# First version of the whole kernel: two pre-norm residual graph blocks, the second ending in a windowed LSTM sweep, with hand-written semaphores on all five engines

A Trainium2 kernel in raw Bass, reviewed for correctness before it was run.

## The reference

~~~python
import numpy as np
import jax
import jax.numpy as jnp
def _softmax(x, axis=-1):
    return jax.nn.softmax(x, axis=axis)
def _gelu(x):
    return jax.nn.gelu(x, approximate=True)
def _silu(x):
    return jax.nn.silu(x)
def _sigmoid(x):
    return jax.nn.sigmoid(x)
def _layernorm(x, axis=-1, eps=1e-05):
    m = jnp.mean(x, axis=axis, keepdims=True)
    v = jnp.var(x, axis=axis, keepdims=True)
    return (x - m) / jnp.sqrt(v + eps)
def _scatter_add(tgt, idx, src, axis=0):
    return tgt.at[idx].add(src)
def _segment_sum(src, seg, n):
    return jax.ops.segment_sum(src, seg, n)
kernel_name = 'mk_adj_preln_d2_adj_r2_984c3d'
def setup_inputs(seed: int=0):
    np.random.seed(seed)
    _w = jnp.asarray
    def _rec_inputs():
        import jax
        import jax.numpy as jnp
        _gk = jax.random.key(seed)
        x = -0.0003929 + 0.9999 * jax.random.normal(jax.random.fold_in(_gk, 1), (32, 256, 128), jnp.float32)
        _a = jax.random.bernoulli(jax.random.fold_in(_gk, 2), 0.03125, (256, 256))
        _a = jnp.logical_or(_a, jnp.swapaxes(_a, -1, -2))
        _a = jnp.logical_or(_a, jnp.eye(256, dtype=bool))
        _af = _a.astype(jnp.float32)
        _af = _af * jax.random.uniform(jax.random.fold_in(_gk, 3), (256, 256), jnp.float32, 0.05, 1)
        adj = _af
        return (x, adj)
    x, adj = _rec_inputs()
    def _L0_gnn_setup():
        import jax, jax.numpy as jnp
        import numpy as np
        EPS = 1e-05
        def _batchnorm(x, gamma, beta):
            mu = jnp.mean(x, axis=0)
            var = jnp.var(x, axis=0)
            return (x - mu) * jax.lax.rsqrt(var + EPS) * gamma + beta
        key = jax.random.key(seed)
        ks = jax.random.split(key, 4)
        b, n, d, h, o = (32, 1024, 128, 256, 128)
        features = jax.random.normal(ks[0], (b, n, d), dtype=jnp.float32)
        A = jax.random.uniform(ks[1], (n, n), dtype=jnp.float32)
        lim1 = float(np.sqrt(6.0 / (d + h)))
        W1 = jax.random.uniform(ks[2], (h, d), minval=-lim1, maxval=lim1, dtype=jnp.float32)
        b1 = jnp.zeros((h,), jnp.float32)
        lim2 = float(np.sqrt(6.0 / (h + o)))
        W2 = jax.random.uniform(ks[3], (o, h), minval=-lim2, maxval=lim2, dtype=jnp.float32)
        b2 = jnp.zeros((o,), jnp.float32)
        g1 = jnp.ones((h,), jnp.float32)
        be1 = jnp.zeros((h,), jnp.float32)
        g2 = jnp.ones((o,), jnp.float32)
        be2 = jnp.zeros((o,), jnp.float32)
        return {'features': features, 'A': A, 'W1': W1, 'b1': b1, 'g1': g1, 'be1': be1, 'W2': W2, 'b2': b2, 'g2': g2, 'be2': be2}
    _L0_gnn_all = _L0_gnn_setup()
    _L0_gnn_in = {k: v for k, v in _L0_gnn_all.items() if k in ('W1', 'b1', 'g1', 'be1', 'W2', 'b2', 'g2', 'be2')}
    del _L0_gnn_all
    def _L1_gnn_setup():
        import jax, jax.numpy as jnp
        import numpy as np
        B, T, D, H = (64, 1024, 128, 128)
        MAX_SKIP = 4
        def _lstm_last(Wih, Whh, bih, bhh, xs):
            N, _, Hd = xs.shape
            bias = bih + bhh
            def step(carry, x_t):
                h, c = carry
                g = x_t @ Wih.T + h @ Whh.T + bias
                i, f, gg, o = jnp.split(g, 4, axis=-1)
                c = jax.nn.sigmoid(f) * c + jax.nn.sigmoid(i) * jnp.tanh(gg)
                h = jax.nn.sigmoid(o) * jnp.tanh(c)
                return ((h, c), None)
            init = (jnp.zeros((N, Hd), xs.dtype), jnp.zeros((N, Hd), xs.dtype))
            (h_last, _), _ = jax.lax.scan(step, init, jnp.swapaxes(xs, 0, 1))
            return h_last
        key = jax.random.key(seed)
        ks = jax.random.split(key, 8)
        s = 0.05
        x = jax.random.normal(ks[0], (B, T, D), jnp.float32)
        adj = jax.random.uniform(ks[1], (T, T), jnp.float32) / T
        Wg0 = jax.random.normal(ks[2], (D, H), jnp.float32) * s
        bg0 = jnp.zeros((H,), jnp.float32)
        Wg1 = jax.random.normal(ks[3], (H, H), jnp.float32) * s
        bg1 = jnp.zeros((H,), jnp.float32)
        Wih = jax.random.normal(ks[4], (MAX_SKIP, 4 * H, H), jnp.float32) * s
        Whh = jax.random.normal(ks[5], (MAX_SKIP, 4 * H, H), jnp.float32) * s
        bih = jax.random.normal(ks[6], (MAX_SKIP, 4 * H), jnp.float32) * s
        bhh = jax.random.normal(ks[7], (MAX_SKIP, 4 * H), jnp.float32) * s
        return dict(x=x, adj=adj, Wg0=Wg0, bg0=bg0, Wg1=Wg1, bg1=bg1, Wih=Wih, Whh=Whh, bih=bih, bhh=bhh)
    _L1_gnn_all = _L1_gnn_setup()
    _L1_gnn_in = {k: v for k, v in _L1_gnn_all.items() if k in ('Wg0', 'bg0', 'Wg1', 'bg1', 'Wih', 'Whh', 'bih', 'bhh')}
    del _L1_gnn_all
    return {'x': x, 'adj': adj, 'L0_gnn_W1': _L0_gnn_in['W1'], 'L0_gnn_b1': _L0_gnn_in['b1'], 'L0_gnn_g1': _L0_gnn_in['g1'], 'L0_gnn_be1': _L0_gnn_in['be1'], 'L0_gnn_W2': _L0_gnn_in['W2'], 'L0_gnn_b2': _L0_gnn_in['b2'], 'L0_gnn_g2': _L0_gnn_in['g2'], 'L0_gnn_be2': _L0_gnn_in['be2'], 'L1_gnn_Wg0': _L1_gnn_in['Wg0'], 'L1_gnn_bg0': _L1_gnn_in['bg0'], 'L1_gnn_Wg1': _L1_gnn_in['Wg1'], 'L1_gnn_bg1': _L1_gnn_in['bg1'], 'L1_gnn_Wih': _L1_gnn_in['Wih'], 'L1_gnn_Whh': _L1_gnn_in['Whh'], 'L1_gnn_bih': _L1_gnn_in['bih'], 'L1_gnn_bhh': _L1_gnn_in['bhh']}
def reference(x, adj, L0_gnn_W1, L0_gnn_b1, L0_gnn_g1, L0_gnn_be1, L0_gnn_W2, L0_gnn_b2, L0_gnn_g2, L0_gnn_be2, L1_gnn_Wg0, L1_gnn_bg0, L1_gnn_Wg1, L1_gnn_bg1, L1_gnn_Wih, L1_gnn_Whh, L1_gnn_bih, L1_gnn_bhh):
    import jax
    import jax.numpy as jnp
    def _L0_gnn_ref(features, A, W1, b1, g1, be1, W2, b2, g2, be2):
        import jax, jax.numpy as jnp
        import numpy as np
        EPS = 1e-05
        def _batchnorm(x, gamma, beta):
            mu = jnp.mean(x, axis=0)
            var = jnp.var(x, axis=0)
            return (x - mu) * jax.lax.rsqrt(var + EPS) * gamma + beta
        b, n, d = features.shape
        A_norm = A + jnp.eye(n, dtype=A.dtype)
        deg = jnp.sum(A_norm, axis=0) + jnp.sum(A_norm, axis=1) - jnp.diagonal(A_norm)
        dinv = jax.lax.rsqrt(deg)
        A_hat = A_norm * dinv[:, None] * dinv[None, :]
        agg = jnp.einsum('nm,bmd->bnd', A_hat, features)
        x = agg.reshape(-1, d)
        h = jax.nn.relu(_batchnorm(x @ W1.T + b1, g1, be1))
        out = h @ W2.T + b2
        out = _batchnorm(out, g2, be2)
        return out.reshape(b, n, -1)
    def _L1_gnn_ref(x, adj, Wg0, bg0, Wg1, bg1, Wih, Whh, bih, bhh):
        import jax, jax.numpy as jnp
        import numpy as np
        B, T, D, H = (64, 1024, 128, 128)
        MAX_SKIP = 4
        def _lstm_last(Wih, Whh, bih, bhh, xs):
            N, _, Hd = xs.shape
            bias = bih + bhh
            def step(carry, x_t):
                h, c = carry
                g = x_t @ Wih.T + h @ Whh.T + bias
                i, f, gg, o = jnp.split(g, 4, axis=-1)
                c = jax.nn.sigmoid(f) * c + jax.nn.sigmoid(i) * jnp.tanh(gg)
                h = jax.nn.sigmoid(o) * jnp.tanh(c)
                return ((h, c), None)
            init = (jnp.zeros((N, Hd), xs.dtype), jnp.zeros((N, Hd), xs.dtype))
            (h_last, _), _ = jax.lax.scan(step, init, jnp.swapaxes(xs, 0, 1))
            return h_last
        h = jax.nn.relu(jnp.einsum('ts,bsh->bth', adj, x @ Wg0 + bg0))
        h = jax.nn.relu(jnp.einsum('ts,bsh->bth', adj, h @ Wg1 + bg1))
        Bv, Tv, Hd = h.shape
        for p in range(1, MAX_SKIP + 1):
            nw = Tv // p
            wins = h[:, :nw * p, :].reshape(Bv * nw, p, Hd)
            last = _lstm_last(Wih[p - 1], Whh[p - 1], bih[p - 1], bhh[p - 1], wins)
            idx = jnp.arange(nw) * p + (p - 1)
            h = h.at[:, idx, :].set(last.reshape(Bv, nw, Hd))
        return h
    h = jnp.maximum(_layernorm(x, axis=-1), 0.0)
    x = x + _L0_gnn_ref(h, adj, L0_gnn_W1, L0_gnn_b1, L0_gnn_g1, L0_gnn_be1, L0_gnn_W2, L0_gnn_b2, L0_gnn_g2, L0_gnn_be2)
    h = jnp.maximum(_layernorm(x, axis=-1), 0.0)
    x = x + _L1_gnn_ref(h, adj, L1_gnn_Wg0, L1_gnn_bg0, L1_gnn_Wg1, L1_gnn_bg1, L1_gnn_Wih, L1_gnn_Whh, L1_gnn_bih, L1_gnn_bhh)
    return x
_drawn_inputs = setup_inputs
def setup_inputs(seed=0):
    import zlib
    import numpy as np
    out = dict(_drawn_inputs(seed))
    spreads = {'L0_gnn_b1': (0.0, 0.8),
     'L0_gnn_g1': (1.0, 0.2),
     'L0_gnn_be1': (0.0, 0.1),
     'L0_gnn_b2': (0.0, 0.8),
     'L0_gnn_g2': (1.0, 0.2),
     'L0_gnn_be2': (0.0, 0.1),
     'L1_gnn_bg0': (0.0, 0.1),
     'L1_gnn_bg1': (0.0, 0.381)}
    factors = {'L1_gnn_Whh': 8.0, 'L1_gnn_bih': 4.329, 'L1_gnn_bhh': 4.322}
    for name, (base, spread) in spreads.items():
        noise = np.random.default_rng([zlib.crc32(name.encode()), seed]).standard_normal(out[name].shape)
        drawn = base * np.exp(spread * noise) if base else spread * noise
        out[name] = jnp.asarray(drawn.astype(out[name].dtype))
    for name, factor in factors.items():
        out[name] = (out[name] * factor).astype(out[name].dtype)
    return out
~~~

## The kernel

A first version; none has passed the check yet.

The kernel keeps `x` resident in SBUF. It runs the normalised-adjacency graph layer with two batch norms, adds the residual, then runs the two-layer graph convolution and the skip LSTM for window lengths 1 to 4. Most products after the aggregations are split into a float32r head and tail and taken as three fast matmuls, to stay near fp32 accuracy. Batches go in groups of four. PSUM banks and scratch buffers alternate by `k`, hardware loops carry the trips, and every hand-over is a counted semaphore. LSTM state is held time-major, then summed, transposed back to rows and added to the residual before the store.

~~~python
import concourse.bass as bass
from concourse import mybir
from contextlib import ExitStack
F32 = mybir.dt.float32
F32R = mybir.dt.float32r
ALU = mybir.AluOpType
ACT = mybir.ActivationFunctionType
AX = mybir.AxisListType
P = 128
KIB = 1024
def gnn_lstm_kernel(nc, x, adj, W1, b1, g1, be1, W2, b2, g2, be2,
                    Wg0, bg0, Wg1, bg1, Wih, Whh, bih, bhh, out):
    B, N, D = x.shape
    TT = N // P
    HH = W1.shape[0] // P
    GB = 4
    NG = B // GB
    GC = GB * N
    BANK = 512
    CHUNKS = NG // 2
    CB = 2 * GB
    CG = TT * CB
    SKIP = Wih.shape[0]
    GATES = Wih.shape[1] // P
    EPS = 1e-5
    R_B1, R_G1, R_BE1 = 0, HH, 2 * HH
    R_B2, R_G2, R_BE2 = 3 * HH, 3 * HH + 1, 3 * HH + 2
    R_BIH = 3 * HH + 3
    R_BHH = R_BIH + SKIP * GATES
    ROWS = R_BHH + SKIP * GATES
    ctx = ExitStack()
    with ctx:
        base = -(-nc.sbuf_base // 64) * 64
        def at(name, shape, dt, offset):
            return nc.alloc_sbuf_tensor_at(name, shape, dt, offset=base + offset)
        def np_prod(dims):
            n = 1
            for d in dims:
                n *= d
            return n
        AT_X, AT_Z, AT_Z2, AT_SCR, AT_WL, AT_SMALL = (k * KIB for k in (0, 32, 96, 128, 160, 188))
        x_row = at("x_row", [P, TT, B, D], F32, AT_X)
        z1 = at("z1", [P, HH, NG, GC], F32, AT_Z)
        h_hi = at("h_hi", [P, NG, GC], F32R, AT_Z)
        h_lo = at("h_lo", [P, NG, GC], F32R, AT_Z + 32 * KIB)
        z2 = at("z2", [P, NG, GC], F32, AT_Z2)
        agg_hi = at("agg_hi", [P, 2, GC], F32R, AT_Z2)
        agg_lo = at("agg_lo", [P, 2, GC], F32R, AT_Z2 + 8 * KIB)
        r_hi = at("r_hi", [P, 2, GC], F32R, AT_Z2 + 16 * KIB)
        r_lo = at("r_lo", [P, 2, GC], F32R, AT_Z2 + 24 * KIB)
        mid_hi = at("mid_hi", [P, 4, BANK], F32R, AT_Z2)
        mid_lo = at("mid_lo", [P, 4, BANK], F32R, AT_Z2 + 8 * KIB)
        cell = at("cell", [P, 4, BANK], F32, AT_Z2 + 16 * KIB)
        normed = at("normed", [P, 2, TT, GB, D], F32, AT_SCR)
        y_col = at("y_col", [P, 2, GC], F32, AT_SCR + 8 * KIB)
        raw_l = at("raw_l", [P, 2 * SKIP - 1, GATES, D], F32, AT_SCR + 8 * KIB)
        raw_a = at("raw_a", [P, TT, N], F32, AT_SCR + 22 * KIB)
        raw_1 = at("raw_1", [P, HH, D], F32, AT_SCR + 24 * KIB)
        raw_2 = at("raw_2", [P, HH * P], F32, AT_SCR + 25 * KIB)
        raw_g = at("raw_g", [P, 2, D], F32, AT_SCR + 26 * KIB)
        raw_bg = at("raw_bg", [P, 2, D], F32, AT_SCR + 27 * KIB)
        raw_v = at("raw_v", [ROWS, D], F32, AT_SCR + 28 * KIB)
        a_norm = at("a_norm", [P, TT, N], F32, AT_SCR + 29 * KIB)
        gate = at("gate", [P, 2, GATES, BANK], F32, AT_SCR)
        h_sum = at("h_sum", [P, 2, GC], F32, AT_SCR + 16 * KIB)
        o_row = at("o_row", [P, 2, TT, GB, D], F32, AT_SCR + 24 * KIB)
        small = {"at": AT_SMALL}
        def sb(name, shape, dt=F32):
            t = at(name, shape, dt, small["at"])
            small["at"] += -(-4 * np_prod(shape[1:]) // 32) * 32
            return t
        NMAT = 2 * SKIP - 1
        wl_hi = at("wl_hi", [P, NMAT, GATES, P], F32R, AT_WL)
        wl_lo = at("wl_lo", [P, NMAT, GATES, P], F32R, AT_WL + NMAT * 2 * KIB)
        ident = sb("ident", [P, P])
        ones = at("ones", [P, P], F32, AT_Z2 + 16 * KIB)
        adj_t = sb("adj_t", [P, TT, N])
        adj_hi = sb("adj_hi", [P, TT, N], F32R)
        adj_lo = sb("adj_lo", [P, TT, N], F32R)
        ahat_t = at("ahat_t", [P, TT, N], F32, AT_Z2 + 20 * KIB)
        w1_hi = at("w1_hi", [P, HH, P], F32R, AT_Z2 + 22 * KIB)
        w1_lo = at("w1_lo", [P, HH, P], F32R, AT_Z2 + 23 * KIB)
        w2_t = sb("w2_t", [P, HH, P])
        wg_hi = sb("wg_hi", [P, 2, P], F32R)
        wg_lo = sb("wg_lo", [P, 2, P], F32R)
        bg_r = sb("bg_r", [P, 2, P], F32R)
        bg_l = at("bg_l", [P, 2, P], F32R, AT_Z2 + 19 * KIB)
        rs_r = at("rs_r", [P, N], F32R, AT_Z2 + 17 * KIB)
        rs_l = at("rs_l", [P, N], F32R, AT_Z2 + 18 * KIB)
        rs_rows = sb("rs_rows", [P, 2, N], F32R)
        vec = sb("vec", [P, ROWS])
        lbias = sb("lbias", [P, SKIP * GATES])
        st1 = sb("st1", [P, HH, 2 * NG, 6])
        st2 = sb("st2", [P, 2 * NG, 6])
        mv = sb("mv", [P, 3, 2])
        sc_a = sb("sc_a", [P, 3])
        sh_a = sb("sh_a", [P, 3])
        tmp = sb("tmp", [P, 8, CG])
        lnst = sb("lnst", [P, CG, 6])
        rstd = sb("rstd", [P, CHUNKS, CG])
        shift = sb("shift", [P, CHUNKS, CG])
        deg = sb("deg", [P, 4, TT])
        ps = ctx.enter_context(nc.psum_tensor("ps", [P, 8, BANK], F32))
        def banks(first, count=2):
            return ps[:, first:first + count, :]
        def sem(name):
            return ctx.enter_context(nc.semaphore(name))
        ld_adj, ld_w, ld_vec, ld_bg, ld_lstm = (sem(n) for n in ("ld_adj", "ld_w", "ld_vec", "ld_bg", "ld_lstm"))
        ld_x = [sem(f"ld_x{c}") for c in range(CHUNKS)]
        x_landed = sem("x_landed")
        const_ready = sem("const_ready")
        setup_ps = sem("setup_ps")
        setup_sb = sem("setup_sb")
        wl_ps, wl_head, wl_done = sem("wl_ps"), sem("wl_head"), sem("wl_done")
        step = sem("step")
        var_ready, sd_ready = sem("var_ready"), sem("sd_ready")
        stat_ready = sem("stat_ready")
        normed_ready, agg_ps, agg_head, agg_tail = (sem(n) for n in ("normed_ready", "agg_ps", "agg_head", "agg_tail"))
        z1_ps, z1_sb = sem("z1_ps"), sem("z1_sb")
        bn1_ready, bn2_ready = sem("bn1_ready"), sem("bn2_ready")
        hid_ready, z2_ps, z2_sb = sem("hid_ready"), sem("z2_ps"), sem("z2_sb")
        y_ready, y_ps, x1_ready = sem("y_ready"), sem("y_ps"), sem("x1_ready")
        stat2_ready = sem("stat2_ready")
        normed2_ready, agg2_ps, agg2_head, agg2_tail = (sem(n) for n in ("normed2_ready", "agg2_ps", "agg2_head", "agg2_tail"))
        r_ps, r_head, r_tail = sem("r_ps"), sem("r_head"), sem("r_tail")
        u_ps, u_head, u_tail = sem("u_ps"), sem("u_head"), sem("u_tail")
        h_ps, h_head, h_tail = sem("h_ps"), sem("h_head"), sem("h_tail")
        gates_ps = sem("gates_ps")
        ig_ready, f_ready, o_ready = sem("ig_ready"), sem("f_ready"), sem("o_ready")
        c_ready, tc_ready, h_done = sem("c_ready"), sem("tc_ready"), sem("h_done")
        sum_ready, out_ps, row_ready = sem("sum_ready"), sem("out_ps"), sem("row_ready")
        out_done = [sem(f"out_done{k}") for k in range(2)]
        STEPS = []
        for w in range(1, SKIP + 1):
            count = N // w
            parts = -(-count * GB // BANK)
            for s in range(w):
                for c in range(parts):
                    STEPS.append((w, s, c * (count // parts), count // parts))
        HALF = NG // 2
        UNITS = len(STEPS) * HALF
        CARRY = sum(s > 0 for _, s, _, _ in STEPS) * HALF
        def seq(t, g, w, s, first, count):
            v = t[:, g, :].rearrange("p (t b) -> p t b", b=GB)
            lo = first * w + s
            return v[:, lo:lo + (count - 1) * w + 1:w, :]
        def steps_of_pair(half, j, n):
            unit = half * UNITS + (n * HALF + 2 * j)
            before = sum(s > 0 for _, s, _, _ in STEPS[:n])
            return unit, half * CARRY + (before * HALF + 2 * j)
        block = ctx.enter_context(nc.Block())
        @block.sync
        def _(sp):
            sp.dma_start(raw_a[:, :, :], adj.rearrange("(t p) m -> p t m", p=P)).then_inc(ld_adj, 16)
            for c in range(CHUNKS):
                for t in range(TT):
                    sp.dma_start(x_row[:, t, c * CB:(c + 1) * CB, :],
                                 x[c * CB:(c + 1) * CB, t * P:(t + 1) * P, :].rearrange("b p d -> p b d")
                                 ).then_inc(ld_x[c], 16)
            for w in range(SKIP):
                sp.dma_start(raw_l[:, w, :, :], Wih[w].rearrange("(q p) d -> p q d", p=P)).then_inc(ld_lstm, 16)
            for w in range(1, SKIP):
                sp.dma_start(raw_l[:, SKIP + w - 1, :, :], Whh[w].rearrange("(q p) d -> p q d", p=P)).then_inc(ld_lstm, 16)
            for c in range(CHUNKS):
                sp.wait_ge(ld_x[c], 16 * TT)
                sp.sem_inc(x_landed, 1)
            for k in range(2):
                sp.sem_inc(out_done[k], 16 * TT)
            with sp.Fori(0, CHUNKS) as i:
                for k in range(2):
                    sp.wait_ge(row_ready, 2 + 2 * i + k + 1)
                    for t in range(TT):
                        sp.dma_start(out[bass.ds(i * CB + k * GB, GB), t * P:(t + 1) * P, :].rearrange("b p d -> p b d"),
                                     o_row[:, k, t, :, :]).then_inc(out_done[k], 16)
            for k in range(2):
                sp.wait_ge(out_done[k], 16 * TT * (CHUNKS + 1))
        @block.gpsimd
        def _(pool):
            pool.dma_start(raw_1[:, :, :], W1.rearrange("(k p) d -> p k d", p=P)).then_inc(ld_w, 16)
            pool.dma_start(raw_2[:, :], W2).then_inc(ld_w, 16)
            pool.dma_start(raw_g[:, 0, :], Wg0).then_inc(ld_w, 16)
            pool.dma_start(raw_g[:, 1, :], Wg1).then_inc(ld_w, 16)
            for row, v in ((R_B1, b1), (R_G1, g1), (R_BE1, be1)):
                pool.dma_start(raw_v[row:row + HH, :], v.rearrange("(k p) -> k p", p=P)).then_inc(ld_vec, 16)
            for row, v in ((R_B2, b2), (R_G2, g2), (R_BE2, be2)):
                pool.dma_start(raw_v[row:row + 1, :], v.rearrange("(k p) -> k p", p=P)).then_inc(ld_vec, 16)
            for row, v in ((R_BIH, bih), (R_BHH, bhh)):
                pool.dma_start(raw_v[row:row + SKIP * GATES, :], v.rearrange("w (q p) -> (w q) p", p=P)).then_inc(ld_vec, 16)
            pool.memset(ident[:, :], 0.0).then_inc(const_ready, 1)
            pool.wait_ge(const_ready, 1)
            pool.affine_select(out=ident[:, :], in_=ident[:, :], compare_op=ALU.not_equal, fill=1.0,
                               base=0, pattern=[[-1, P]], channel_multiplier=1).then_inc(const_ready, 1)
            pool.memset(ones[:, :], 1.0).then_inc(const_ready, 1)
            pool.memset(rs_rows[:, :, :].bitcast(F32), 0.0).then_inc(const_ready, 1)
            pool.memset(raw_bg[:, :, :], 0.0).then_inc(const_ready, 1)
            pool.wait_ge(const_ready, 5)
            for q in (0, 32, 64):
                for layer, v in ((0, bg0), (1, bg1)):
                    pool.dma_start(raw_bg[q:q + 1, layer, :], v.rearrange("(k p) -> k p", p=P)).then_inc(ld_bg, 16)
            with pool.Fori(0, 2) as half:
                with pool.Fori(0, 2) as j:
                    for k in range(2):
                        unit, _ = steps_of_pair(half, j, len(STEPS) - 1)
                        pool.wait_ge(h_done, 2 + unit + k + 1)
                        pool.wait_ge(out_ps, half * HALF + 2 * j + k + 1)
                        g = half * HALF + 2 * j + k
                        pool.tensor_tensor(h_sum[:, k, :].rearrange("p (b t) -> p b t", b=GB),
                                           h_hi[:, g, :].bitcast(F32).rearrange("p (t b) -> p b t", b=GB),
                                           h_lo[:, g, :].bitcast(F32).rearrange("p (t b) -> p b t", b=GB),
                                           ALU.add).then_inc(sum_ready, 1)
        @block.tensor
        def _(pe):
            def three(dst, w_hi, w_lo, m_hi, m_lo, start, stop):
                pe.matmul(dst, w_hi, m_hi, start=start, stop=False, skip_group_check=True)
                pe.matmul(dst, w_hi, m_lo, start=False, stop=False, skip_group_check=True)
                return pe.matmul(dst, w_lo, m_hi, start=False, stop=stop, skip_group_check=True)
            pe.sem_inc(y_ps, 2)
            pe.sem_inc(out_ps, 2)
            pe.wait_ge(const_ready, 5)
            pe.wait_ge(ld_adj, 16)
            for m in range(TT):
                for n in range(TT):
                    last = pe.transpose(ps[:, 0, m * N + n * P:m * N + (n + 1) * P],
                                        raw_a[:, n, m * P:(m + 1) * P], ident[:, :])
            last.then_inc(setup_ps, 1)
            pe.wait_ge(ld_w, 64)
            for k in range(HH):
                pe.transpose(ps[:, 1, k * P:(k + 1) * P], raw_1[:, k, :], ident[:, :])
                last = pe.transpose(ps[:, 1, (HH + k) * P:(HH + k + 1) * P], raw_2[:, k * P:(k + 1) * P], ident[:, :])
            last.then_inc(setup_ps, 1)
            pe.wait_ge(ld_vec, 16 * 8)
            pe.transpose(ps[:, 2, 0:ROWS], raw_v[:, :], ident[0:ROWS, 0:ROWS]).then_inc(setup_ps, 1)
            pe.wait_ge(setup_sb, 1)
            for m in range(TT):
                last = pe.matmul(ps[:, 3, 0:N], ones[:, :], adj_t[:, m, :], start=m == 0, stop=m == TT - 1)
            last.then_inc(setup_ps, 1)
            pe.wait_ge(setup_sb, 2)
            for m in range(TT):
                for n in range(TT):
                    last = pe.transpose(ps[:, 4, m * N + n * P:m * N + (n + 1) * P],
                                        a_norm[:, n, m * P:(m + 1) * P], ident[:, :])
            last.then_inc(setup_ps, 1)
            pe.wait_ge(setup_sb, 3)
            with pe.Fori(0, CHUNKS) as i:
                for k in range(2):
                    pe.wait_ge(normed_ready, 2 * i + k + 1)
                    pe.wait_ge(agg_tail, 2 * i + k + 1)
                    for b in range(GB):
                        for m in range(TT):
                            last = pe.matmul(ps[:, 2 * k + b // 2, (b % 2) * N:(b % 2 + 1) * N],
                                             normed[:, k, m, b, :], ahat_t[:, m, :], start=m == 0, stop=m == TT - 1)
                    last.then_inc(agg_ps, 1)
                for k in range(2):
                    pe.wait_ge(agg_tail, 2 + 2 * i + k + 1)
                    for hh in range(HH):
                        pe.wait_ge(z1_sb, 2 * (2 * i + k) + hh + 1)
                        for c in range(2):
                            cols = slice(c * BANK, (c + 1) * BANK)
                            last = three(ps[:, 4 + 2 * hh + c, :], w1_hi[:, hh, :], w1_lo[:, hh, :],
                                         agg_hi[:, k, cols], agg_lo[:, k, cols], True, True)
                        last.then_inc(z1_ps, 1)
            pe.wait_ge(ld_lstm, 16 * NMAT)
            for n in range(NMAT):
                if n >= 4:
                    pe.wait_ge(wl_done, n - 3)
                for q in range(GATES):
                    last = pe.transpose(ps[:, n % 4, q * P:(q + 1) * P], raw_l[:, n, q, :], ident[:, :])
                last.then_inc(wl_ps, 1)
            with pe.Fori(0, CHUNKS) as i:
                for k in range(2):
                    pe.wait_ge(hid_ready, 2 * i + k + 1)
                    pe.wait_ge(z2_sb, 2 * i + k + 1)
                    for c in range(2):
                        for hh in range(HH):
                            last = pe.matmul(ps[:, 4 + 2 * k + c, :], w2_t[:, hh, :],
                                             z1[:, hh, 2 * i + k, c * BANK:(c + 1) * BANK],
                                             start=hh == 0, stop=hh == HH - 1)
                    last.then_inc(z2_ps, 1)
            with pe.Fori(0, CHUNKS) as i:
                for k in range(2):
                    pe.wait_ge(y_ready, 2 * i + k + 1)
                    pe.wait_ge(x1_ready, 2 * i + k + 1)
                    for t in range(TT):
                        for b in range(GB):
                            last = pe.transpose(ps[:, 4 + 2 * k + t, b * D:(b + 1) * D],
                                                y_col[:, k, b * N + t * P:b * N + (t + 1) * P], ident[:, :])
                    last.then_inc(y_ps, 1)
            pe.wait_ge(x1_ready, 2 + NG)
            with pe.Fori(0, CHUNKS) as i:
                for k in range(2):
                    pe.wait_ge(normed2_ready, 2 * i + k + 1)
                    pe.wait_ge(u_tail, 2 * i + k + 1)
                    for b in range(GB):
                        for m in range(TT):
                            last = pe.matmul(ps[:, 2 * k + b // 2, (b % 2) * N:(b % 2 + 1) * N],
                                             normed[:, k, m, b, :], adj_t[:, m, :], start=m == 0, stop=m == TT - 1)
                    last.then_inc(agg2_ps, 1)
                for k in range(2):
                    pe.wait_ge(agg2_tail, 2 * i + k + 1)
                    pe.wait_ge(h_tail, 2 * i + k + 1)
                    for c in range(2):
                        dst = ps[:, 4 + 2 * k + c, :]
                        cols = slice(c * BANK, (c + 1) * BANK)
                        pe.matmul(dst, bg_r[:, 0, :], rs_rows[:, :, :], start=True, stop=False, skip_group_check=True)
                        last = three(dst, wg_hi[:, 0, :], wg_lo[:, 0, :], agg_hi[:, k, cols], agg_lo[:, k, cols], False, True)
                    last.then_inc(r_ps, 1)
                for k in range(2):
                    pe.wait_ge(r_tail, 2 * i + k + 1)
                    for n in range(GB * TT):
                        cols = slice(n * P, (n + 1) * P)
                        dst = ps[:, 2 * k + n // 4, (n % 4) * P:(n % 4 + 1) * P]
                        pe.matmul(dst, r_hi[:, k, cols], wg_hi[:, 1, :], start=True, stop=False, skip_group_check=True)
                        pe.matmul(dst, r_hi[:, k, cols], wg_lo[:, 1, :], start=False, stop=False, skip_group_check=True)
                        last = pe.matmul(dst, r_lo[:, k, cols], wg_hi[:, 1, :], start=False, stop=True, skip_group_check=True)
                    last.then_inc(u_ps, 1)
                for k in range(2):
                    pe.wait_ge(u_tail, 2 + 2 * i + k + 1)
                    for c in range(2):
                        pe.matmul(ps[:, 4 + 2 * k + c, :], bg_r[:, 1, :], rs_rows[:, :, :],
                                  start=True, stop=False, skip_group_check=True)
                    for b in range(GB):
                        for m in range(TT):
                            cols = slice(b * N + m * P, b * N + (m + 1) * P)
                            last = three(ps[:, 4 + 2 * k + b // 2, (b % 2) * N:(b % 2 + 1) * N],
                                         agg_hi[:, k, cols], agg_lo[:, k, cols],
                                         adj_hi[:, m, :], adj_lo[:, m, :], False, m == TT - 1)
                    last.then_inc(h_ps, 1)
            pe.wait_ge(h_tail, 2 + NG)
            with pe.Fori(0, 2) as half:
                for n, (w, s, first, count) in enumerate(STEPS):
                    cols = count * GB
                    with pe.Fori(0, 2) as j:
                        unit, _ = steps_of_pair(half, j, n)
                        for k in range(2):
                            g = half * HALF + 2 * j + k
                            x_hi, x_lo = (seq(t, g, w, s, first, count) for t in (h_hi, h_lo))
                            if n == 0:
                                pe.wait_ge(row_ready, half * HALF + 2)
                            pe.wait_ge(o_ready, unit + k + 1)
                            if s == 0 and w > 1:
                                pe.wait_ge(h_done, 2 + unit + k - HALF + 1)
                            order = (0, 2, 1, 3) if s else (0, 2, 3)
                            for q in order:
                                last = three(ps[:, 4 * k + q, 0:cols], wl_hi[:, w - 1, q, :], wl_lo[:, w - 1, q, :],
                                             x_hi, x_lo, True, s == 0)
                            if s:
                                pe.wait_ge(h_done, 2 + unit + k - HALF + 1)
                                m_hi, m_lo = mid_hi[:, 2 * j + k, 0:cols], mid_lo[:, 2 * j + k, 0:cols]
                                for q in order:
                                    last = three(ps[:, 4 * k + q, 0:cols], wl_hi[:, SKIP + w - 2, q, :],
                                                 wl_lo[:, SKIP + w - 2, q, :], m_hi, m_lo, False, True)
                            last.then_inc(gates_ps, 1)
                with pe.Fori(0, 2) as j:
                    for k in range(2):
                        done = half * HALF + 2 * j + k
                        pe.wait_ge(sum_ready, done + 1)
                        pe.wait_ge(o_ready, (half + 1) * UNITS + 2)
                        pe.wait_ge(row_ready, done + 1)
                        for t in range(TT):
                            for b in range(GB):
                                last = pe.transpose(ps[:, 2 * k + t, b * D:(b + 1) * D],
                                                    h_sum[:, k, b * N + t * P:b * N + (t + 1) * P], ident[:, :])
                        last.then_inc(out_ps, 1)
        @block.scalar
        def _(act):
            act.sem_inc(z1_sb, 2)
            act.sem_inc(o_ready, 2)
            def sqrt(n, width):
                act.wait_ge(var_ready, n + 1)
                act.activation(tmp[:, 1, 0:width], tmp[:, 0, 0:width], ACT.Sqrt).then_inc(sd_ready, 1)
            def normalise(c, k, done):
                for t in range(TT):
                    for b in range(GB):
                        n = t * CB + k * GB + b
                        last = act.activation(normed[:, k, t, b, :], x_row[:, t, c * CB + k * GB + b, :], ACT.Relu,
                                              bias=shift[:, c, n:n + 1], scale=rstd[:, c, n:n + 1])
                last.then_inc(done, 1)
            def both(first):
                return banks(first).rearrange("p a c -> p (a c)")
            sqrt(0, TT)
            sqrt(1, CG)
            act.wait_ge(stat_ready, 1)
            for k in range(2):
                normalise(0, k, normed_ready)
            for c in range(1, CHUNKS):
                sqrt(1 + c, CG)
            def first_half(i, more):
                for k in range(2):
                    act.wait_ge(agg_ps, 2 * i + k + 1)
                    act.activation(agg_hi[:, k, :], both(2 * k), ACT.Copy).then_inc(agg_head, 1)
                if more:
                    act.wait_ge(stat_ready, i + 2)
                for k in range(2):
                    for hh in range(HH):
                        act.wait_ge(z1_ps, 2 * (2 * i + k) + hh + 1)
                        act.activation(z1[:, hh, 2 * i + k, :], both(4 + 2 * hh), ACT.Copy).then_inc(z1_sb, 1)
                    if more:
                        normalise(i + 1, k, normed_ready)
            with act.Fori(0, CHUNKS - 1) as i:
                first_half(i, True)
            first_half(CHUNKS - 1, False)
            sqrt(1 + CHUNKS, HH)
            for n in range(NMAT):
                act.wait_ge(wl_ps, n + 1)
                act.activation(wl_hi[:, n, :, :].rearrange("p q c -> p (q c)"), ps[:, n % 4, :], ACT.Copy).then_inc(wl_head, 1)
            act.wait_ge(bn1_ready, 1)
            with act.Fori(0, CHUNKS) as i:
                for k in range(2):
                    for hh in range(HH):
                        v = z1[:, hh, 2 * i + k, :]
                        last = act.activation(v, v, ACT.Relu, bias=sh_a[:, hh:hh + 1], scale=sc_a[:, hh:hh + 1])
                    last.then_inc(hid_ready, 1)
            sqrt(2 + CHUNKS, 1)
            act.wait_ge(bn2_ready, 1)
            with act.Fori(0, CHUNKS) as i:
                for k in range(2):
                    act.wait_ge(y_ps, 2 * i + k + 1)
                    act.activation(y_col[:, k, :], z2[:, 2 * i + k, :], ACT.Identity,
                                   bias=sh_a[:, 2:3], scale=sc_a[:, 2:3]).then_inc(y_ready, 1)
                sqrt(3 + CHUNKS + i, CG)
            def graph_layers(i, more):
                for k in range(2):
                    act.wait_ge(agg2_ps, 2 * i + k + 1)
                    act.activation(agg_hi[:, k, :], both(2 * k), ACT.Copy).then_inc(agg2_head, 1)
                for k in range(2):
                    act.wait_ge(r_ps, 2 * i + k + 1)
                    act.activation(r_hi[:, k, :], both(4 + 2 * k), ACT.Relu).then_inc(r_head, 1)
                if more:
                    normalise(i + 1, 0, normed2_ready)
                for k in range(2):
                    act.wait_ge(u_ps, 2 * i + k + 1)
                    act.activation(agg_hi[:, k, :], both(2 * k), ACT.Copy).then_inc(u_head, 1)
                if more:
                    normalise(i + 1, 1, normed2_ready)
                for k in range(2):
                    act.wait_ge(h_ps, 2 * i + k + 1)
                    act.activation(h_hi[:, 2 * i + k, :].rearrange("p (t b) -> p t b", b=GB),
                                   both(4 + 2 * k).rearrange("p (b t) -> p t b", b=GB), ACT.Relu).then_inc(h_head, 1)
            act.wait_ge(stat2_ready, CHUNKS)
            for k in range(2):
                normalise(0, k, normed2_ready)
            with act.Fori(0, CHUNKS - 1) as i:
                graph_layers(i, True)
            graph_layers(CHUNKS - 1, False)
            with act.Fori(0, 2) as half:
                for n, (w, s, first, count) in enumerate(STEPS):
                    cols = count * GB
                    def function(k, q, func):
                        col = (w - 1) * GATES + q
                        return act.activation(gate[:, k, q, 0:cols], ps[:, 4 * k + q, 0:cols], func,
                                              bias=lbias[:, col:col + 1])
                    with act.Fori(0, 2) as j:
                        unit, _ = steps_of_pair(half, j, n)
                        for k in range(2):
                            act.wait_ge(gates_ps, unit + k + 1)
                            act.wait_ge(h_done, unit + k + 1)
                            function(k, 0, ACT.Sigmoid)
                            function(k, 2, ACT.Tanh).then_inc(ig_ready, 1)
                            if s:
                                function(k, 1, ACT.Sigmoid).then_inc(f_ready, 1)
                            function(k, 3, ACT.Sigmoid).then_inc(o_ready, 1)
                        for k in range(2):
                            act.wait_ge(c_ready, unit + k + 1)
                            act.activation(gate[:, k, 2, 0:cols], cell[:, 2 * j + k, 0:cols], ACT.Tanh).then_inc(tc_ready, 1)
        @block.vector
        def _(dve):
            for s in (agg_tail, z2_sb, x1_ready, u_tail, h_tail, h_done, row_ready):
                dve.sem_inc(s, 2)
            links = {"value": 0, "count": 0}
            def link(instruction):
                links["value"] = links["value"] + 1
                links["count"] += 1
                instruction.then_inc(step, 1)
                dve.wait_ge(step, links["value"])
            def rsqrt(n, width, dst):
                v, sd, r, e, c = (tmp[:, t, 0:width] for t in range(5))
                dve.wait_ge(sd_ready, n + 1)
                link(dve.reciprocal(r, sd))
                link(dve.tensor_tensor(e, r, r, ALU.mult))
                link(dve.tensor_tensor(e, e, v, ALU.mult))
                link(dve.tensor_scalar(c, e, -0.5, 1.5, ALU.mult, ALU.add))
                link(dve.tensor_tensor(dst, r, c, ALU.mult))
            def split(head, tail, src):
                link(dve.tensor_copy(head, src))
                return dve.tensor_tensor(tail, src, head.bitcast(F32), ALU.subtract)
            LN_LINKS = 11
            def layernorm_stats(c, n, done):
                for t in range(TT):
                    for b in range(CB):
                        last = dve.bn_stats(lnst[:, t * CB + b, :], x_row[:, t, c * CB + b, :])
                link(last)
                even, odd, mean2 = lnst[:, :, 1], lnst[:, :, 4], tmp[:, 5, :]
                link(dve.tensor_tensor(mean2, even, odd, ALU.add))
                link(dve.tensor_tensor(tmp[:, 6, :], even, odd, ALU.subtract))
                link(dve.tensor_tensor(tmp[:, 6, :], tmp[:, 6, :], tmp[:, 6, :], ALU.mult))
                link(dve.tensor_tensor(tmp[:, 7, :], lnst[:, :, 2], lnst[:, :, 5], ALU.add))
                link(dve.tensor_scalar(tmp[:, 7, :], tmp[:, 7, :], 1.0 / D, EPS, ALU.mult, ALU.add))
                dve.scalar_tensor_tensor(out=tmp[:, 0, :], in0=tmp[:, 6, :], scalar=0.25, in1=tmp[:, 7, :],
                                         op0=ALU.mult, op1=ALU.add).then_inc(var_ready, 1)
                rsqrt(n, CG, rstd[:, c, :])
                dve.scalar_tensor_tensor(out=shift[:, c, :], in0=mean2, scalar=-0.5, in1=rstd[:, c, :],
                                         op0=ALU.mult, op1=ALU.mult).then_inc(done, 1)
            def batchnorm_affine(n, stats, first, width, rows, done):
                bias, gamma, beta = (vec[:, r:r + width] for r in rows)
                for k, s in enumerate(stats):
                    last = dve.bn_aggr(mv[:, first + k, :], s)
                link(last)
                mean, var = mv[:, first:first + width, 0], mv[:, first:first + width, 1]
                mu, d = tmp[:, 5, 0:width], tmp[:, 6, 0:width]
                scale, shift_ = sc_a[:, first:first + width], sh_a[:, first:first + width]
                dve.tensor_scalar(tmp[:, 0, 0:width], var, EPS, None, ALU.add).then_inc(var_ready, 1)
                link(dve.tensor_tensor(mu, mean, bias, ALU.add))
                link(dve.tensor_tensor(d, bias, mu, ALU.subtract))
                rsqrt(n, width, scale)
                link(dve.tensor_tensor(scale, scale, gamma, ALU.mult))
                link(dve.tensor_tensor(d, d, scale, ALU.mult))
                dve.tensor_tensor(shift_, d, beta, ALU.add).then_inc(done, 1)
            def both(first):
                return banks(first).rearrange("p a c -> p (a c)")
            row, col, diag, total = (deg[:, k, :] for k in range(4))
            dinv = row
            dve.wait_ge(const_ready, 5)
            dve.wait_ge(ld_adj, 16)
            dve.reduce_sum(row, raw_a[:, :, :], axis=AX.X)
            for t in range(TT):
                block_ = slice(t * P, (t + 1) * P)
                link(dve.tensor_tensor(a_norm[:, t, block_], raw_a[:, t, block_], ident[:, :], ALU.mult))
                link(dve.reduce_sum(diag[:, t:t + 1], a_norm[:, t, block_], axis=AX.X))
            dve.wait_ge(setup_ps, 1)
            dve.tensor_copy(adj_t[:, :, :].rearrange("p t n -> p (t n)"), ps[:, 0, :]).then_inc(setup_sb, 1)
            dve.wait_ge(setup_sb, 1)
            link(dve.reduce_sum(col, adj_t[:, :, :], axis=AX.X))
            link(dve.scalar_tensor_tensor(out=total, in0=row, scalar=1.0, in1=col, op0=ALU.add, op1=ALU.add))
            dve.tensor_tensor(tmp[:, 0, 0:TT], total, diag, ALU.subtract).then_inc(var_ready, 1)
            link(dve.tensor_copy(a_norm[:, :, :], raw_a[:, :, :]))
            for t in range(TT):
                block_ = slice(t * P, (t + 1) * P)
                link(dve.tensor_tensor(a_norm[:, t, block_], a_norm[:, t, block_], ident[:, :], ALU.add))
            rsqrt(0, TT, dinv)
            for t in range(TT):
                last = dve.tensor_scalar(a_norm[:, t, :], a_norm[:, t, :], dinv[:, t:t + 1], None, ALU.mult)
            last.then_inc(setup_sb, 1)
            dve.wait_ge(setup_ps, 2)
            w1_ps = ps[:, 1, 0:HH * P].rearrange("p (k c) -> p k c", k=HH)
            split(w1_hi[:, :, :], w1_lo[:, :, :], w1_ps)
            dve.tensor_copy(w2_t[:, :, :], ps[:, 1, HH * P:2 * HH * P].rearrange("p (k c) -> p k c", k=HH))
            dve.wait_ge(setup_ps, 3)
            link(dve.tensor_copy(vec[:, :], ps[:, 2, 0:ROWS]))
            dve.tensor_tensor(lbias[:, :], vec[:, R_BIH:R_BIH + SKIP * GATES], vec[:, R_BHH:R_BHH + SKIP * GATES], ALU.add)
            split(adj_hi[:, :, :], adj_lo[:, :, :], adj_t[:, :, :])
            split(wg_hi[:, :, :], wg_lo[:, :, :], raw_g[:, :, :])
            dve.wait_ge(ld_bg, 16 * 6)
            link(split(bg_r[:, :, :], bg_l[:, :, :], raw_bg[:, :, :]))
            dve.tensor_copy(bg_r[64:65, :, :], bg_l[64:65, :, :].bitcast(F32))
            dve.wait_ge(setup_ps, 4)
            link(split(rs_r[:, :], rs_l[:, :], ps[:, 3, 0:N]))
            for c in range(2):
                dve.tensor_copy(rs_rows[0:1, c, :], rs_r[0:1, :].bitcast(F32))
                dve.tensor_copy(rs_rows[32:33, c, :], rs_l[32:33, :].bitcast(F32))
                dve.tensor_copy(rs_rows[64:65, c, :], rs_r[64:65, :].bitcast(F32))
            dve.wait_ge(setup_ps, 5)
            for m in range(TT):
                last = dve.tensor_scalar(ahat_t[:, m, :], ps[:, 4, m * N:(m + 1) * N], dinv[:, m:m + 1], None, ALU.mult)
            last.then_inc(setup_sb, 1)
            start = links["value"]
            with dve.Fori(0, CHUNKS) as c:
                links["value"], links["count"] = c * LN_LINKS + start, 0
                dve.wait_ge(x_landed, c + 1)
                layernorm_stats(c, 1 + c, stat_ready)
                assert links["count"] == LN_LINKS
            links["value"] = start + CHUNKS * LN_LINKS
            with dve.Fori(0, CHUNKS) as i:
                for k in range(2):
                    dve.wait_ge(agg_head, 2 * i + k + 1)
                    dve.tensor_tensor(agg_lo[:, k, :], both(2 * k), agg_hi[:, k, :].bitcast(F32),
                                      ALU.subtract).then_inc(agg_tail, 1)
                for k in range(2):
                    for hh in range(HH):
                        dve.wait_ge(z1_sb, 2 + 2 * (2 * i + k) + hh + 1)
                        for c in range(2):
                            dve.bn_stats(st1[:, hh, 2 * (2 * i + k) + c, :],
                                         z1[:, hh, 2 * i + k, c * BANK:(c + 1) * BANK]).then_inc(step, 1)
            links["value"] = links["value"] + NG * HH * 2
            dve.wait_ge(step, links["value"])
            batchnorm_affine(1 + CHUNKS, [st1[:, hh, :, :] for hh in range(HH)], 0, HH, (R_B1, R_G1, R_BE1), bn1_ready)
            for n in range(NMAT):
                dve.wait_ge(wl_head, n + 1)
                dve.tensor_tensor(wl_lo[:, n, :, :].rearrange("p q c -> p (q c)"), ps[:, n % 4, :],
                                  wl_hi[:, n, :, :].rearrange("p q c -> p (q c)").bitcast(F32),
                                  ALU.subtract).then_inc(wl_done, 1)
            with dve.Fori(0, CHUNKS) as i:
                for k in range(2):
                    dve.wait_ge(z2_ps, 2 * i + k + 1)
                    dve.tensor_copy(z2[:, 2 * i + k, :], both(4 + 2 * k)).then_inc(z2_sb, 1)
                    dve.wait_ge(z2_sb, 2 + 2 * i + k + 1)
                    for c in range(2):
                        dve.bn_stats(st2[:, 2 * (2 * i + k) + c, :],
                                     z2[:, 2 * i + k, c * BANK:(c + 1) * BANK]).then_inc(step, 1)
            links["value"] = links["value"] + NG * 2
            dve.wait_ge(step, links["value"])
            batchnorm_affine(2 + CHUNKS, [st2[:, :, :]], HH, 1, (R_B2, R_G2, R_BE2), bn2_ready)
            start = links["value"]
            with dve.Fori(0, CHUNKS) as i:
                links["value"], links["count"] = i * LN_LINKS + start, 0
                for k in range(2):
                    dve.wait_ge(y_ps, 2 + 2 * i + k + 1)
                    g4 = x_row[:, :, bass.ds((2 * i + k) * GB, GB), :]
                    dve.tensor_tensor(g4, banks(4 + 2 * k).rearrange("p t (b d) -> p t b d", b=GB), g4,
                                      ALU.add).then_inc(x1_ready, 1)
                dve.wait_ge(x1_ready, 2 + 2 * i + 2)
                layernorm_stats(i, 3 + CHUNKS + i, stat2_ready)
            links["value"] = start + CHUNKS * LN_LINKS
            with dve.Fori(0, CHUNKS) as i:
                for k in range(2):
                    dve.wait_ge(agg2_head, 2 * i + k + 1)
                    dve.tensor_tensor(agg_lo[:, k, :], both(2 * k), agg_hi[:, k, :].bitcast(F32),
                                      ALU.subtract).then_inc(agg2_tail, 1)
                for k in range(2):
                    dve.wait_ge(r_head, 2 * i + k + 1)
                    dve.scalar_tensor_tensor(out=r_lo[:, k, :], in0=both(4 + 2 * k), scalar=0.0,
                                             in1=r_hi[:, k, :].bitcast(F32), op0=ALU.max,
                                             op1=ALU.subtract).then_inc(r_tail, 1)
                for k in range(2):
                    dve.wait_ge(u_head, 2 * i + k + 1)
                    dve.tensor_tensor(agg_lo[:, k, :], both(2 * k), agg_hi[:, k, :].bitcast(F32),
                                      ALU.subtract).then_inc(u_tail, 1)
                for k in range(2):
                    dve.wait_ge(h_head, 2 * i + k + 1)
                    head = h_hi[:, 2 * i + k, :].rearrange("p (t b) -> p t b", b=GB)
                    dve.scalar_tensor_tensor(out=h_lo[:, 2 * i + k, :].rearrange("p (t b) -> p t b", b=GB),
                                             in0=both(4 + 2 * k).rearrange("p (b t) -> p t b", b=GB), scalar=0.0,
                                             in1=head.bitcast(F32), op0=ALU.max, op1=ALU.subtract).then_inc(h_tail, 1)
            PRODUCTS = sum((3 if s else 2) for _, s, _, _ in STEPS) * HALF
            start = links["value"]
            with dve.Fori(0, 2) as half:
                before = 0
                for n, (w, s, first, count) in enumerate(STEPS):
                    cols = count * GB
                    per_pair = 2 * (3 if s else 2)
                    with dve.Fori(0, 2) as j:
                        links["value"] = start + half * PRODUCTS + (before + j * per_pair)
                        links["count"] = 0
                        unit, carried = steps_of_pair(half, j, n)
                        for k in range(2):
                            i_, f_, g_ = (gate[:, k, q, 0:cols] for q in range(3))
                            c_ = cell[:, 2 * j + k, 0:cols]
                            dve.wait_ge(ig_ready, unit + k + 1)
                            if s == 0:
                                dve.tensor_tensor(c_, i_, g_, ALU.mult).then_inc(c_ready, 1)
                            else:
                                dve.tensor_tensor(i_, i_, g_, ALU.mult)
                                dve.wait_ge(f_ready, carried + k + 1)
                                link(dve.tensor_tensor(f_, f_, c_, ALU.mult))
                                dve.tensor_tensor(c_, i_, f_, ALU.add).then_inc(c_ready, 1)
                        for k in range(2):
                            g = half * HALF + 2 * j + k
                            tc_, o_ = gate[:, k, 2, 0:cols], gate[:, k, 3, 0:cols]
                            dve.wait_ge(tc_ready, unit + k + 1)
                            link(dve.tensor_tensor(o_, o_, tc_, ALU.mult))
                            if s == w - 1:
                                hi, lo = (seq(t, g, w, s, first, count) for t in (h_hi, h_lo))
                                o_ = o_.rearrange("p (t b) -> p t b", b=GB)
                            else:
                                hi, lo = mid_hi[:, 2 * j + k, 0:cols], mid_lo[:, 2 * j + k, 0:cols]
                            split(hi, lo, o_).then_inc(h_done, 1)
                        assert links["count"] == per_pair
                    before += 2 * per_pair
                with dve.Fori(0, 2) as j:
                    for k in range(2):
                        done = half * HALF + 2 * j + k
                        dve.wait_ge(out_ps, 2 + done + 1)
                        dve.wait_ge(out_done[k], 16 * TT * (half * 2 + j + 1))
                        dve.tensor_tensor(o_row[:, k, :, :, :], banks(2 * k).rearrange("p t (b d) -> p t b d", b=GB),
                                          x_row[:, :, bass.ds(done * GB, GB), :], ALU.add).then_inc(row_ready, 1)
_INS = ['x', 'adj', 'L0_gnn_W1', 'L0_gnn_b1', 'L0_gnn_g1', 'L0_gnn_be1', 'L0_gnn_W2', 'L0_gnn_b2', 'L0_gnn_g2',
        'L0_gnn_be2', 'L1_gnn_Wg0', 'L1_gnn_bg0', 'L1_gnn_Wg1', 'L1_gnn_bg1', 'L1_gnn_Wih', 'L1_gnn_Whh',
        'L1_gnn_bih', 'L1_gnn_bhh']
def kernel(**inputs):
    import numpy as _np
    import concourse.bacc as _bacc
    from concourse import mybir as _mybir
    from concourse.bass_utils import run_bass_kernel_spmd as _run
    nc = _bacc.Bacc("TRN2", target_bir_lowering=False, num_devices=1)
    arrays, args = {}, []
    for name in _INS:
        a = _np.ascontiguousarray(inputs[name])
        arrays[f"in_{name}_dram"] = a
        args.append(nc.dram_tensor(f"in_{name}_dram", a.shape, _mybir.dt.from_np(a.dtype), kind="ExternalInput").ap())
    shape = arrays["in_x_dram"].shape
    args.append(nc.dram_tensor("out_0_dram", shape, _mybir.dt.from_np(_np.dtype("float32")), kind="ExternalOutput").ap())
    gnn_lstm_kernel(nc, *args)
    r = _run(nc, [arrays], core_ids=[0])
    return r.results[0]["out_0_dram"]
~~~

## The check

The check is the build for the chip, then a run in the instruction-level simulator with its race detector on. The run must end, and the outputs must be finite and agree with the reference within bounds. The ways it can end:

A. it passes
B. a data race: two accesses to the same memory (SBUF, PSUM or DRAM) that nothing orders, a PSUM bank conflict among them
C. a semaphore race: a wait that different increments can meet, or an increment or clear that is not ordered with a wait and can change what the wait sees
D. deadlock or hang: instructions wait on each other for ever, whether the build finds the cycle, the simulator stops, or the run times out
E. NaN or inf turns up in an output or on the way
F. wrong values: finite, but they differ from the reference by more than the check allows
G. a read of memory that was never written or still holds another tile's data, or an access out of bounds
H. the build refuses the kernel: no space, an operand or instruction that the hardware rules do not allow, or a check of the builder such as low-precision accumulation
I. the chip stops the program with an error

## The review, before the run

Sizes: TT=2, HH=2, NG=8, GC=1024, CHUNKS=4, CG=16. STEPS has 11 entries, so UNITS=44, CARRY=24 and PRODUCTS=112.

**SBUF.** The fixed regions end at 188 KiB and the small tensors add about 15.4 KiB, so 203.4 KiB fits. The aliases are separated in time:
- `y_col` over `raw_l`: ACT has already waited on every `wl_ps`.
- `z2` over `agg_*`, `w1_*` and `ahat_t`: `z2_ps` comes after every PE read of them.
- `h_hi`/`h_lo` over `z1`, `mid_*`/`cell` over `agg_*`/`r_*`, and `o_row` over the raw tensors: all ordered through PE.

**PSUM.** The aggregations of `normed` write banks 0–3 after `agg_tail` or `u_tail`, and the `z1`, `z2` and `r` projections use 4–7. In the LSTM, bank `4*k+q` is reused after `o_ready >= unit+k+1`. With the initial 2, that means unit u-2 has been fully read. Half 1 starts only at `row_ready >= 6`, when all four output rows of half 0 have left banks 0–3. No bank conflict found. Repeated `start=True` in a bank is safe: the Trainium skill's PSUM page says it clears written-bits, not data, and each column group has finished by then.

**Counts.**
- `layernorm_stats` makes 6+5=11 links, matching LN_LINKS.
- The `bn_stats` increments are 32 and 16, matching the adjustments to `links`.
- LSTM links are 2 or 3 per unit and sum to 112 per half.
- `f_ready` uses `carried`, which counts only s>0 steps.
- `var_ready` and `sd_ready` indices 0–10 agree on both engines.
- `out_done[k]` starts at 32, rises 32 per chunk, and each level is consumed before the next DMA is issued.

**Same-engine reads.** RAW chains on DVE go through `link`, another wait of DVE on its own increment, or a round trip to ACT. The unlinked `i_*g_` product is covered by the linked `f_*c_` behind it. `raw_g` is read without a direct `ld_w` wait, but `setup_ps >= 2` implies it.

**Deadlock.** PE waits on `h_done` for unit u-4, ACT on u-2, and DVE on the current pair. No cycle found.

**Algebra.** Degree, two-sided scaling, bias times row sum over rows 0/32/64, batch-norm shift, gate order, `Wih`/`Whh` indices and window strides all match. The window-3 slice ends at 255.

**Least trusted: the Pool sum.** The output view is `h_sum[:, k, :].rearrange("p (b t) -> p b t", b=GB)`, of shape [128, 4, 256]. Both inputs use `rearrange("p (t b) -> p t b", b=GB)`, of shape [128, 256, 4].

All three views walk their 1024 contiguous elements in plain linear order, so nothing is permuted. `h_sum` column n receives time n//4, batch n%4.

PE then reads `h_sum[:, k, b*N + t*P:b*N + (t+1)*P]`, which takes column n as batch n//256, time n%256. Column 4 holds (t=1, b=0) but goes out as (b=0, t=4). Column 256 holds (t=64, b=0) but goes out as (b=1, t=0). Only columns 0 and 1023 of each group land correctly.

The correct permutation appears where ACT writes `h_hi`: there the `(t b)` and `(b t)` sides are both viewed as `p t b`. The Pool line lacks this. No later step undoes it; `o_row` simply adds `x_row` to the transposed blocks. The result is finite and ordered, with the LSTM term scrambled across batch and time, far beyond any tolerance.

What remains open is whether the builder objects first. Element counts agree (1024 each), but the dimension lists differ. The elementwise calls elsewhere match shapes carefully, as in `o_.rearrange("p (t b) -> p t b", b=GB)`, which hints at a possible shape check. The matmuls do pair [128, 2, 256] with [128, 512]. Another build risk is the fp32 memset through `rs_rows[:, :, :].bitcast(F32)` into a float32r operand. A DMA semaphore pre-raised by `sp.sem_inc(out_done[k], 16 * TT)` departs from the Trainium skill's DMA page, which asks for zero at first DMA use.

Chances: A 4%, B 4%, C 2%, D 2%, E 1%, F 57%, G 2%, H 27%, I 1%.

Forecast: F.

## The result

The version passed the check.

## Why

The run shows only that the whole kernel builds, ends without a reported race, and agrees with the reference. Which lines carry that comes from reading. The slips named below were not run.

**Pool sum.** The inputs are `h_hi[:, g, :].bitcast(F32).rearrange("p (t b) -> p b t", b=GB)` and the same for `h_lo`. The output is `h_sum[:, k, :].rearrange("p (b t) -> p b t", b=GB)`. All three views are [128, 4, 256]. The inputs step by 4 along time and the output by 1, so column `b*256 + t` receives time t of batch b. The transposes read `h_sum[:, k, b * N + t * P:b * N + (t + 1) * P]`, which is that layout. Had the inputs been viewed as `p t b`, every view would walk 1024 elements in storage order, and the LSTM term would be scrambled.

**LSTM buffers reused every second unit.** Let u be `unit + k`, counted from 0.
- PE refills banks `4*k+q` after `pe.wait_ge(o_ready, unit + k + 1)`. ACT pre-raises `o_ready` by 2, so u-1 real increments are needed. Unit u-2, the last LSTM unit to use those banks, has then been read.
- ACT refills `gate` after `act.wait_ge(h_done, unit + k + 1)`, with the same head start. DVE has then finished unit u-2. A threshold one lower would let either engine overwrite data still in use.

**State across steps.** PE waits on `2 + unit + k - HALF + 1`. At n=2, j=0, k=0 in the first half, `unit` is 8 and the threshold is 7. Five units are therefore done, the last being unit 4, which is step 1 of the same group. Step 0 precedes it in DVE order. For s > 0 the `x_hi` reads come before the wait, but the s=0 wait of the same window has already covered them. DVE overwrites `mid_*` only after `gates_ps`, ACT and `tc_ready`.

**Output.** Pool waits `out_ps >= done+1` and PE waits `row_ready >= done+1`, both pre-raised by 2. The slot's last user, `done-2`, has therefore finished. The second half starts at `row_ready` 6, which is four rows plus 2. `out_done[k]` goes 32, 64, 96, 128, 160. DVE requires `16 * TT * (half * 2 + j + 1)` before it rewrites `o_row`, and SP ends on 160.

**DVE chain.** `link` waits on its own increment before the next instruction. Layer-norm statistics make 6+5=11 links, matching `LN_LINKS`. The loops add 32 and 16 `bn_stats` increments, and both are added to `links["value"]`. One missed count would let a chained read start early or leave a wait unsatisfied.

**PSUM groups.** `u` opens four 128-column groups per bank, each closed before the next. By the page the review cites, a start clears written-bits over the bank and leaves data, so finished columns survive.

**Build questions.** The pass shows that the float32r `bitcast` memset, the pairing of [128, 2, 256] with [128, 512] in matmul, and the pre-raised DMA semaphore were all accepted.

Not settled: the margin to the bounds, and whether all three terms of each split product are needed. No run with a part left out is shown.

## On a chip

The Trainium skill's DMA page asks that a DMA semaphore be 0 at first DMA use, while `sp.sem_inc(out_done[k], 16 * TT)` raises it to 32 beforehand; the simulator accepted this, and no chip run is shown. The error of the chip's own Sqrt table, and of its Sigmoid and Tanh tables over the ten LSTM steps, is also left open, since nothing shown says how closely the simulator follows them.

## The review in hindsight

The forecast of F rests on a misquoted line. The review says: "Both inputs use `rearrange("p (t b) -> p t b", b=GB)`, of shape [128, 256, 4]." The printed Pool call has `rearrange("p (t b) -> p b t", b=GB)` on both inputs, with shape [128, 4, 256].

The column arithmetic that follows is sound for the misquoted pattern, except that columns 341 and 682 would land correctly as well as 0 and 1023, but it does not describe this kernel. The statement "The Pool line lacks this" is false, because the permutation is on that very line.

The same misreading fed the H chance: "the dimension lists differ" does not hold, as all three views have equal shapes.

Copying the right-hand side of each pattern from the source would have shown it. So would tracing one element: `h_hi` column 4 is t=1, b=0, and in the `p b t` view it sits at index (0, 1), which is `h_sum` column 1, where PE expects it.

The counts of links, `o_ready`, `h_done`, `row_ready` and `out_done` were right, and the run reported no race or deadlock. With the Pool line read correctly, no worked-out fault remained.

## What to carry to other kernels

When a layout change is made through `rearrange`, copy both sides of every pattern exactly and trace at least one element that the two storage orders put in different columns, from the writer's storage to the reader's slice. Equal shapes with different strides can permute; views that all walk storage in order do not.

For a buffer alternated over two slots with a semaphore raised by 2 in advance, subtract the head start from the threshold and check that the last completed user is unit u-2.
